# A change to a kernel

A Trainium2 kernel in raw Bass. Each change is traced through the code before it is run; then its result is given, and at the end why.

## The inputs

From the reference program:

~~~python
kernel_name = 'mk_recurrent_d1_jaxref_r4_da2846'
_drawn_inputs = setup_inputs
def setup_inputs(seed: int=0):
    np.random.seed(seed)
    _w = jnp.asarray
    def _L0_attn_setup():
        import jax, jax.numpy as jnp
        import numpy as np
        D_IN = 512
        D_OUT = 512
        NUM_HEADS = 16
        HEAD_DIM = D_OUT // NUM_HEADS
        BLOCK_SIZE = 512
        BATCH = 4
        key = jax.random.key(seed)
        k_x, k_q, k_k, k_v, k_o = jax.random.split(key, 5)
        scale = 1.0 / np.sqrt(D_IN)
        return {'x': jax.random.normal(k_x, (BATCH, BLOCK_SIZE, D_IN), dtype=jnp.float32), 'Wq': jax.random.normal(k_q, (D_OUT, D_IN), dtype=jnp.float32) * scale, 'Wk': jax.random.normal(k_k, (D_OUT, D_IN), dtype=jnp.float32) * scale, 'Wv': jax.random.normal(k_v, (D_OUT, D_IN), dtype=jnp.float32) * scale, 'Wo': jax.random.normal(k_o, (D_OUT, D_OUT), dtype=jnp.float32) * scale}
    _L0_attn_in = _L0_attn_setup()
    def _L0_ffn_setup():
        import jax, jax.numpy as jnp
        import numpy as np
        B, S, D, H = (4, 512, 512, 2048)
        def fwht(x):
            orig_shape = x.shape
            n = orig_shape[-1]
            x = x.reshape(-1, n)
            h = 1
            while h < n:
                xb = x.reshape(-1, n // (2 * h), 2, h)
                a = xb[:, :, 0, :]
                b = xb[:, :, 1, :]
                x = jnp.stack([a + b, a - b], axis=2).reshape(-1, n)
                h *= 2
            scale = jnp.asarray(1.0 / np.sqrt(n), dtype=x.dtype)
            return (x * scale).reshape(orig_shape)
        key = jax.random.key(seed)
        kx, k1, k2, k3 = jax.random.split(key, 4)
        x = jax.random.normal(kx, (B, S, D), dtype=jnp.float32)
        W1 = jax.random.normal(k1, (H, D), dtype=jnp.float32) * (1.0 / np.sqrt(D))
        W2 = jax.random.normal(k2, (D, H), dtype=jnp.float32) * (1.0 / np.sqrt(H))
        W3 = jax.random.normal(k3, (H, D), dtype=jnp.float32) * (1.0 / np.sqrt(D))
        return {'x': x, 'W1': W1, 'W2': W2, 'W3': W3}
    _L0_ffn_in = _L0_ffn_setup()
    _d = {'L0_attn_x': _L0_attn_in['x'], 'L0_attn_Wq': _L0_attn_in['Wq'], 'L0_attn_Wk': _L0_attn_in['Wk'], 'L0_attn_Wv': _L0_attn_in['Wv'], 'L0_attn_Wo': _L0_attn_in['Wo'], 'L0_ffn_W1': _L0_ffn_in['W1'], 'L0_ffn_W2': _L0_ffn_in['W2'], 'L0_ffn_W3': _L0_ffn_in['W3']}
    _x0 = _d['L0_attn_x']
    _d['L0_attn_x'] = jax.random.normal(jax.random.fold_in(jax.random.key(seed), 1), (2, 1024, 512), dtype=_x0.dtype)
    del _x0
    return _d
def setup_inputs(seed=0):
    import zlib
    import numpy as np
    out = dict(_drawn_inputs(seed))
    spreads = {}
    factors = {}
    for name, (base, spread) in spreads.items():
        noise = np.random.default_rng([zlib.crc32(name.encode()), seed]).standard_normal(out[name].shape)
        drawn = base * np.exp(spread * noise) if base else spread * noise
        out[name] = jnp.asarray(drawn.astype(out[name].dtype))
    for name, factor in factors.items():
        out[name] = (out[name] * factor).astype(out[name].dtype)
    return out
~~~

## The kernel

This version passes the check below. Parts that the changes do not touch are left out, as marked.

~~~python
import concourse.bass as bass
from concourse import mybir
from contextlib import ExitStack
import itertools
F32 = mybir.dt.float32
F32R = mybir.dt.float32r
F16 = mybir.dt.float16
BF16 = mybir.dt.bfloat16
ALU = mybir.AluOpType
ACT = mybir.ActivationFunctionType
AX = mybir.AxisListType
P = 128
B, S, D = 2, 1024, 512
HID = 2048
NH, DH = 16, 32
KT = D // P
JT = HID // P
NT = S // P
W = 512
NC = S // W
TPC = W // P
SCALE = float(DH) ** -0.5
EPS = 1e-5
ONES_AFTER = [3, 4, 5]
X_TOP = 2048.0
W2_SCALE = 0.5 * float(HID) ** -0.5
MASKED = -1e38
VC = 66
VN = 2 * DH + 1
STACK = 3 * DH
STACK_LOADS = 3 * 16
QK_STORES = 2 * 16
STEPS = [(c, k) for c in range(NC) for k in range(TPC * (c + 1))]
NS = len(STEPS)
MAX_ORDER = [7, 0, 5, 1, 6, 2, 4, 3]
NE = 4
SLOTS = NH * NS
DRAIN = 6
CT_AT = 0
FFN_PRE = 8
MAX_AT = [-3, -2, -1, 0, 1, 3, 4, 5]
FIRST_MAX_AT = [None, None, 0, 1, 2, 3, 4, 5]
MT_AT = 7
V_TOP = 1024.0
LOWEST = -3e38
CTX_AT = [7, 10, 15]
COPY_AT = [8, 4]
SQUARES_AT = 11
SCALE_AT, HIGH_AT = [1, 2], [2, 3]
WO_AT = [1, 2, 7, 9]
WV_ABS_AFTER = {5: (0, 1), 6: (2, 3)}
BOUND_AFTER = 9
WV_AT = {10: (0, 1), 11: (2, 3)}
MAX_BEFORE = {1: [0], 2: [1, 2], 3: [3, 4], 4: [5, 6], 5: [7]}
MT_BEFORE = 7
NB = 4
GROUPS = 4
LAST_SLAB_AT = 4
GMM = 3 * KT
FFN_SHARE = [4, 5, 4, 3, 5, 3, 4, 4, 4, 3, 5, 4]
X_PARTS = [(0, 1), (1, 2), (2, 3), (3, 4), (4, 6), (6, 8)]
XT_AFTER = {4: (4,), 5: (5,), 6: (6, 7)}
X16_AFTER = {2: (0,), 3: (1,), 4: (2, 3), 7: (6, 7), 8: (4,), 9: (5,)}
X16_ORDER = [t for g in sorted(X16_AFTER) for t in X16_AFTER[g]]
SCAN_AFTER = {10: (1,), 13: (2, 3)}
SQUARES_AFTER = {8: (0,), 13: (1,)}
SQUARES_OF_V = {4: (2,), 5: (3,)}
SCAN_FIRST, SCAN_GROUP = 4, 2
SPLIT_WK_AFTER, ROOT_AFTER = 1, 2
BUSY_FIRST, BUSY_LAST = 42, 6
STATS_AT = [(0, 1), (1, 1)]
NORM_AT = [(1, 0), (2, 0)]
FFN_ALL = NH * GROUPS * GMM
def ffn_upto(g):
    even, last = SLOTS - NS, SLOTS + 2
    if g < even:
        return FFN_PRE + (g + 1) // NS * GROUPS * GMM + sum(FFN_SHARE[:(g + 1) % NS])
    done = FFN_PRE + even * GROUPS * GMM // NS
    return min(FFN_ALL, done + (FFN_ALL - done) * (g + 1 - even) // (last + 1 - even))
def ffn_slot(i):
    return next(g for g in range(-1, SLOTS + DRAIN) if ffn_upto(g) > i)
def build(nc, x, wq, wk, wv, wo, w1w3, w2, hadamard, out):
    qk_parts = nc.dram_tensor("qk_parts", [4, D, S], F32R, kind="Internal").ap()
    w2b_dram = nc.dram_tensor("w2_butterflied", [JT, P, D], F32, kind="Internal").ap()
    g_dram = nc.dram_tensor("w2_transformed", [2, P, JT, D], F32R, kind="Internal").ap()
    ctx = ExitStack()
    with ctx:
        def sb(name, shape, dt, stack=ctx):
            return stack.enter_context(nc.sbuf_tensor(name, shape, dt))
        def bank(name, banks=1):
            return ctx.enter_context(nc.psum_tensor(name, [P, banks, W], F32))
        def sem(name):
            return ctx.enter_context(nc.semaphore(name))
# ... lines 94 to 117 left out
        with ExitStack() as r:
            qk_st = [sb(f"qk_st{i}", [P, 2, S], F32R, r) for i in (1, 2)]
        wo_hi = sb("wo_hi", [P, KT, D], F32R)
        wo_lo = sb("wo_lo", [P, KT, D], F32R)
        with ExitStack() as r:
            widths = [min(W, (c + 1) * W - k * P) for c, k in STEPS]
# ... lines 124 to 155 left out
        g_hi, g_lo = [sb("g_hi0", [P, JT // 2, D], F32R)], [sb("g_lo0", [P, JT // 2, D], F32R)]
        ct_hi = [sb(f"ct_hi{i}", [P, KT, P], F32R) for i in range(2)]
        ct_lo = [sb(f"ct_lo{i}", [P, KT, P], F32R) for i in range(2)]
        g_hi.append(sb("g_hi1", [P, JT // 2, D], F32R))
        g_lo.append(sb("g_lo1", [P, JT // 2, D], F32R))
# ... lines 161 to 164 left out
        F = [bank("f0"), bank("f1")]
        SB = [bank("s0"), bank("s1")]
        M = bank("m", 2)
        X = bank("xs")
        O = bank("o")
# ... lines 170 to 200 left out
        ffn_ps, tanh_done, gate_done, hidden_done = (
            sem(n) for n in ("ffn_ps", "tanh_done", "gate_done", "hidden_done"))
        ct_ps, ct_hi_done, ct_lo_done, attn_ps, attn_done = (
            sem(n) for n in ("ct_ps", "ct_hi_done", "ct_lo_done", "attn_ps", "attn_done"))
        w2_hi, w2_lo = ([v[:].rearrange("p k c -> p (k c)")[:, i * D:(i + 1) * D] for i in range(2)]
                        for v in (h_hi[1], h_lo[1]))
# ... lines 207 to 219 left out
        NQ = 2 * KT
        def split_no(b, i):
            return b * NQ + i
        raw = [*stage, w13[:, 0, :], w13[:, 1, :]]
        def weights_loaded(b, i):
            return (b * len(range(i % 5, NQ, 5)) + i // 5 + 1) * 16
        def begin_at_one(e, *counters):
            for s in counters:
                e.sem_inc(s, 1)
        def after(e, s, count):
            if count > 0:
                e.wait_ge(s, count)
        ENGINES = 5
        def end_phase(e, n):
            e.drain().then_inc(phase_done, 1)
            e.wait_ge(phase_done, ENGINES * n)
        QK_GROUPS = ([(c, m, o) for c in range(NC - 1) for m in range(2) for o in range(KT)]
                     + [(NC - 1, m, o) for o in range(KT) for m in range(2)])
        NQK = len(QK_GROUPS)
        NG = NQK + NT
        FIRST_HEAD_GROUP = NQK - 2 * KT + 1
        FIRST_STACK = FIRST_HEAD_GROUP + 2
        def group_bank(g):
            return (F[0], O if g < NQK else SB[0], X if g < NQK else O, F[1])[g % 4][:, 0, :]
        def xt_bank(t):
            return (SB[0][:, 0, :], SB[1][:, 0, :], M[:, 0, :], M[:, 1, :])[t % 4]
        def w13_sum_bank(n):
            return X[:, 0, W - len(scan_groups[n]):W]
        scan_groups = [range(1), range(1, SCAN_FIRST)] + [range(t, t + SCAN_GROUP) for t in range(SCAN_FIRST, NH, SCAN_GROUP)]
        SUM_PLAN = {-1: 1, **{scan_groups[n][-1] - SCAN_FIRST + 1: n for n in range(2, len(scan_groups))}}
        def scan_tile(t):
            if t < SCAN_FIRST:
                return (w13[:], stages[:, 0:2, :], wv_raw[:, 0:2, :], wv_raw[:, 2:4, :])[t]
            return scan[:]
        def tiles_of(n):
            return slice(scan_groups[n][0], scan_groups[n][-1] + 1)
        def scale_steps(t):
            return 5 * next(n + 1 for n, tiles in enumerate(scan_groups) if t in tiles)
        def x16_no(b, t):
            return b * NT + X16_ORDER.index(t) + 1
        def score_cols(c, k):
            need, end = max(c * W, k * P), (c + 1) * W
            return min(need, end - 2 * P), need, end
        def max_parts(t):
            half = (t + 1) * P // 2
            if t >= TPC:
                return M[:].rearrange("p b w -> p (b w)")[:, W - half:W + half], [(0, half), (half, 2 * half)]
            return X[:, 0, 0:(t + 1) * P], [(0, (t + 1) * P)]
        def masked_by_matmul(n):
            return 0 < n < NH
        def ct_bank(t):
            return (X[:, 0, :], M[:, 1, :])[t] if t < 2 else SB[t % 2][:, 0, :]
        def had_bank(a):
            return (X, O)[a % 2][:, 0, :]
        def diagonal(s):
            c, k = STEPS[s]
            return k - c * TPC if k >= c * TPC else None
        def stacks_loaded(n):
            b, j = divmod(n, NH)
            return (b * len(range(j % 3, NH, 3)) + j // 3 + 1) * STACK_LOADS
        def load_stack(sp, n):
            for part, of in enumerate((slice(0, 3, 2), slice(0, 4, 3), slice(1, 3))):
                sp.dma_start(qk_st[n % NH % 3][part * DH:(part + 1) * DH].bitcast(F32),
                             qk_parts[of, n % NH * DH:(n % NH + 1) * DH, :].rearrange("w d s -> d w s").bitcast(F32)
                             ).then_inc(stack_in[n % NH % 3], 16)
        def masks_before(n, s):
            return n * NT + sum(diagonal(i) is not None for i in range(s))
        def hidden_part(n, c):
            return hidden[:, n % NH:n % NH + 1, c * W:(c + 1) * W]
        def max_slots(j):
            return [max(0, at + NS * (j - 1)) for at in MAX_AT] if j > 1 else FIRST_MAX_AT
        MAX_PLAN = {}
        for j in range(1, NH):
            for r, at in enumerate(max_slots(j)):
                if at is not None:
                    MAX_PLAN.setdefault(at, []).append((j, r))
        CTX_PLAN = {}
        for q in range(0, SLOTS, TPC):
            at = min(q // NS * NS + CTX_AT[q % NS // TPC], SLOTS + 2)
            CTX_PLAN.setdefault(at, []).append((q, q + TPC))
        MT_PLAN = {NS * (j - 1) + MT_AT: j for j in range(1, NH)}
        WO_PLAN = {SLOTS - NS + at: kt for kt, at in enumerate(WO_AT)}
        GROUP_PLAN = {}
# ... lines 303 to 307 left out
        def _(sp):
            begin_at_one(sp, *y_stored)
            def load_weight(b, i):
                if i >= 5:
                    sp.wait_ge(split_lo, split_no(b, i) - 4)
                sp.dma_start(raw[i % 5], (wq, wk)[i // KT][i % KT * P:(i % KT + 1) * P, :]
                             ).then_inc(weight_in[i % 5], 16)
            def load_first(b):
                xv = x[b].rearrange("(t p) d -> p t d", p=P)
                def load_part(i):
                    at = slice(*X_PARTS[i])
                    sp.dma_start(xb[:, at, :], xv[:, at, :]).then_inc(x_loaded[i], 16)
# ... lines 320 to 328 left out
            def load_slab(s):
                if s >= 2:
                    sp.wait_ge(wht_stored, (s - 1) * 16)
                sp.dma_start(wht_in[s % 2][:], w2[:, :, s * P:(s + 1) * P].rearrange("a p d -> p a d")
                             ).then_inc(wht_loaded[s % 2], 16)
            def store_slab(s):
                sp.wait_ge(wht_step, (s + 1) * 16)
                sp.dma_start(w2b_dram[:, :, s * P:(s + 1) * P].rearrange("a p d -> p a d"), wht_in[s % 2][:]
                             ).then_inc(wht_stored, 16)
            SLABS = {9: (store_slab, 0), 12: (load_slab, 2), 15: (store_slab, 1)}
            def project(b):
                for i in range(5 if b == 0 else NQ - 1, NQ):
                    load_weight(b, i)
                if b > 0:
# ... lines 343 to 371 left out
            def scan_w13(t):
                if t > SCAN_FIRST:
                    sp.wait_ge(w13_sum, t)
                elif t == 1:
                    sp.wait_ge(split_lo, NQ)
                elif t == 2:
                    sp.wait_ge(wv_lo_done, KT)
                sp.dma_start(scan_tile(t), w1w3[t]).then_inc(scan_in[t % 3], 16)
            def load_w13(n):
                after(sp, w13_lo_done, 4 * n)
                after(sp, wo_lo_done, n // NH * KT)
                if n % NH == 0:
                    sp.wait_ge(split_lo, split_no(n // NH, 5))
                sp.dma_start(w13[:], w1w3[n % NH]).then_inc(w13_in, 16)
            def store_maxima(n):
                sp.wait_ge(m_lo_done, n + 1)
                for row, part in ((STACK, m_hi), (STACK + 1, m_lo)):
                    sp.dma_start(q_st[n % NH % 3][row:row + 1, :].rearrange("o (t p) -> o t p", p=P).bitcast(F32),
                                 part[:].bitcast(F32)).then_inc(m_in, 16)
            def heads(b):
# ... lines 392 to 408 left out
                for half in range(2):
                    after(sp, wo_lo_done, b * KT + 2 * half if half else 0)
                    sp.dma_start(w13[:], wo[half * 2 * P:(half + 1) * 2 * P, :].rearrange("(k p) d -> p k d", p=P)
                                 ).then_inc(wo_in, 16)
# ... lines 413 to 420 left out
            def load_w2b(a):
                sp.dma_start(raw[a % 5], w2b_dram[a]).then_inc(w2_in[a % 5], 16)
            def tail(b):
                if b == 0:
                    for a in range(0, JT, 2):
# ... lines 426 to 430 left out
                        for part, src in ((0, g_hi), (1, g_lo)):
                            sp.dma_start(g_dram[part, :, a:a + 2, :].bitcast(F32), src[half][:, at:at + 2, :].bitcast(F32)
                                         ).then_inc(g_stored, 16)
                else:
                    sp.wait_ge(g_stored, JT * 16)
                    sp.wait_ge(pv_done, B * NH * NS)
# ... lines 437 to 441 left out
                def load_x(t, i):
                    sp.dma_start(x_in[i][:], x[b, bass.ds(t * P, P), :]).then_inc(x_again[i], 16)
                def store_y(tp, i):
                    sp.wait_ge(y_done[i], tp + (b * NT // 2 + 1))
                    sp.dma_start(out[b, bass.ds((tp * 2 + i) * P, P), :], y[i][:]).then_inc(y_stored[i], 16)
# ... lines 447 to 473 left out
        def _(pool):
# ... lines 475 to 485 left out
            def slab_step(s, st, half, part):
                if s == D // P - 1:
                    src, dst = (wht_in[1], wht_in[0]) if st % 2 == 0 else (wht_in[0], wht_in[1])
                elif s == 2 and st >= 2:
                    src, dst = (wht_in[0], wht_in[1]) if st % 2 == 0 else (wht_in[1], wht_in[0])
                else:
                    src, dst = (wht_in[s % 2], wht_mid) if st % 2 == 0 else (wht_mid, wht_in[s % 2])
                h = 1 << st
                sv = src[:].rearrange("p (g two h) d -> p g two (h d)", two=2, h=h)
# ... lines 495 to 504 left out
                if n > 1:
                    at = (slice(None), slice(part * n // 2, (part + 1) * n // 2))
                    o, a, c = dv[at][:, :, half, :], sv[at][:, :, 0, :], sv[at][:, :, 1, :]
                else:
                    at = slice(part * h * P // 2, (part + 1) * h * P // 2)
                    o, a, c = dv[:, :, half, at], sv[:, :, 0, at], sv[:, :, 1, at]
                pool.tensor_tensor(o, a, c, ALU.subtract if half else ALU.add).then_inc(wht_step, 1)
            def transform_slab(s, stages=4):
                for st in range(stages):
                    for half in range(2):
                        for part in range(2):
                            slab_step(s, st, half, part)
            def mask(q):
                pool.wait_ge(exp_done, q + 1)
                pool.sem_inc(mask_begun, 1)
                e = expd[q % NE][:, 0:P]
                pool.affine_select(out=e, in_=e, compare_op=ALU.is_ge, fill=0.0, base=0, pattern=[[1, P]],
                                   channel_multiplier=-1).then_inc(mask_done, 1)
            def w13_low(n, piece):
                pool.wait_ge(w13_hi_done, 2 * n + piece // 2 + 1)
                at = (slice(None), piece // 2, slice(piece % 2 * (D // 2), (piece % 2 + 1) * (D // 2)))
                pool.wait_ge(w13_scaled, 2 * n + piece // 2 + 1)
                pool.tensor_tensor(w13_lo[n % 2][at], w13[at], w13_hi[n % 2][at], ALU.subtract
                                   ).then_inc(w13_lo_done, 1)
            def combine(n, c):
                pool.wait_ge(o_copied, n * NC + c + 1)
                pool.tensor_tensor(o_sb[c][:, :, 0:DH], o_sb[c][:, :, 0:DH], o_sb[c][:, :, DH:2 * DH], ALU.add
                                   ).then_inc(sum_done, 1)
                pool.wait_ge(rden_done, n * NC + c + 1)
                pool.wait_ge(sum_done, n * NC + c + 1)
                j = n % NH
                pool.tensor_tensor(ctx_nat[:, c * TPC:(c + 1) * TPC, j * DH:(j + 1) * DH], o_sb[c][:, :, 0:DH],
                                   rden[c][:].unsqueeze(2).broadcast_to([P, TPC, DH]), ALU.mult
                                   ).then_inc(ctx_done, 1)
            late = iter([(st, half, part) for st in range(2, 4) for half in range(2) for part in range(2)])
            def late_steps(count):
                for st, half, part in itertools.islice(late, count):
                    slab_step(2, st, half, part)
# ... lines 543 to 582 left out
        def _(act):
            def split_weight(b, i):
                act.wait_ge(weight_in[i % 5], weights_loaded(b, i))
                act.activation(w_hi[i // KT][:, i % KT, :], raw[i % 5], ACT.Copy).then_inc(split_hi, 1)
            def split_wv(b, kt):
                act.wait_ge(wv_scaled, b * KT + kt + 1)
                act.activation(w_hi[2][:, kt, :], wv_raw[:, kt, :], ACT.Copy).then_inc(wv_hi_done, 1)
            def root(b, half):
                c = slice(half * TPC, (half + 1) * TPC)
                act.wait_ge(var_done, 2 * b + half + 1)
                act.activation(std[:, c], var[:, c], ACT.Sqrt).then_inc(sqrt_done, 1)
            def xt(b, t):
                act.wait_ge(xt_ps, b * NT + t + 1)
                if b > 0 and t == 0:
                    act.wait_ge(h_used[0], 1 + b * NT)
                act.activation(xt_hi[:, :, t * P:(t + 1) * P], xt_bank(t).rearrange("p (k c) -> p k c", k=KT),
                               ACT.Copy).then_inc(xt_hi_done, 1)
            def x16(b, t):
                act.wait_ge(xt_lo_done, b * NT + t + 1)
                act.activation(x16_hi[:, :, t * P:(t + 1) * P], xt_bank(t).rearrange("p (k c) -> p k c", k=KT),
                               ACT.Copy, scale=X_TOP).then_inc(x16_hi_done, 1)
            def project(b):
                def qk(g):
                    act.wait_ge(proj_ps, b * NG + g + 1)
                    if b > 0 or g >= NB:
                        act.wait_ge(qk_stored[g % NB], (b * NQK + g) // NB * QK_STORES)
                    act.activation(qk_hi[g % NB][:], group_bank(g), ACT.Copy,
                                   scale=SCALE if QK_GROUPS[g][1] == 0 else 1.0).then_inc(proj_hi_done, 1)
                if b == 0:
                    root(b, 0)
# ... lines 613 to 652 left out
            def scale_w13(n, m):
                act.wait_ge(w13_in, (n + 1) * 16)
                if n < NH:
                    act.wait_ge(w13_scale_step, scale_steps(n))
                act.activation(w13[:, m, :], w13[:, m, :], ACT.Copy, scale=w13_scale[:, n % NH:n % NH + 1]
                               ).then_inc(w13_scaled, 1)
            def exp(q):
                c, k = STEPS[q % NS]
                start, need, end = score_cols(c, k)
                act.wait_ge(scores_ps, q + 1)
                after(act, p_lo_done, q - NE + 1)
                act.activation(expd[q % NE][:, 0:end - need], SB[q % 2][:, 0, need - start:end - start],
                               ACT.Exp).then_inc(exp_done, 1)
            def probs_hi(q):
                n, s = divmod(q, NS)
                _, need, end = score_cols(*STEPS[s])
                act.wait_ge(exp_done, q + 1)
                if diagonal(s) is not None:
                    act.wait_ge(mask_done, masks_before(n, s) + 1)
                after(act, pv_done, q - NS + 1)
                act.activation(p_hi[s][:], expd[q % NE][:, 0:end - need], ACT.Copy
                               ).then_inc(p_hi_done, 1)
            def copy_o(n, c):
                act.wait_ge(pv_done, n * NS + (NS if c else TPC))
                after(act, ctx_done, (n - 1) * NC + c + 1)
                act.activation(o_sb[c][:], O[:, 0, 0:TPC * VN].rearrange("p (t v) -> p t v", v=VN), ACT.Copy
                               ).then_inc(o_copied, 1)
            def tanh(n, c):
                act.wait_ge(ffn_ps, n * GROUPS + 2 * c + 1)
                if n == 3 * KT and c == 0:
                    act.wait_ge(wht_step, D // P * 16)
                if n == 3 * KT + 2 and c == 0:
                    act.wait_ge(wht_stored, D // P * 16)
                after(act, w13_scale_step, scale_steps(n) if n < NH else 0)
                act.activation(hidden_part(n, c), F[0][:], ACT.Tanh, scale=w13_half[:, n % NH:n % NH + 1]).then_inc(tanh_done, 1)
            def w13_squares(n):
                if n == 0:
                    act.wait_ge(w13_in, 16)
                else:
                    act.wait_ge(scan_in[n % 3], (n + 2) // 3 * 16)
                act.wait_ge(ssq_ready, 1)
                act.activation(scan_tile(n) if n else w13_hi[0][:], scan_tile(n), ACT.Square,
                               accum_out=w13_ssq[:, n:n + 1]).then_inc(w13_sum, 1)
            def w13_high(n, m):
                after(act, ffn_ps, (n - 1) * GROUPS)
                act.wait_ge(w13_scaled, 2 * n + m + 1)
                act.activation(w13_hi[n % 2][:, m, :], w13[:, m, :], ACT.Copy).then_inc(w13_hi_done, 1)
            def maxima_hi(n):
                act.wait_ge(mt_ps, n + 1)
                if n - 1 in SUM_PLAN:
                    act.wait_ge(w13_sum_ps, SUM_PLAN[n - 1] + 1)
                after(act, m_in, n * 32)
                act.activation(m_hi[:], X[0:NT, 0, 0:P], ACT.Copy, scale=-1.0).then_inc(m_hi_done, 1)
            def heads(b):
# ... lines 707 to 709 left out
                for i in range(NB):
                    act.wait_ge(qk_stored[i], (b + 1) * (NQK // NB) * QK_STORES)
                for g in range(SLOTS + DRAIN):
                    j, s = divmod(g, NS)
                    if s == COPY_AT[0] and j < NH:
                        copy_o(n0 + j, 0)
                    if s == COPY_AT[1] and j > 0:
                        copy_o(n0 + j - 1, 1)
                    if g < SLOTS:
                        exp(n0 * NS + g)
                    if 1 <= g <= SLOTS:
                        probs_hi(n0 * NS + g - 1)
                    for jf, c, m in GROUP_PLAN.get(g - 1, []):
# ... lines 723 to 731 left out
                    if g - 1 in MT_PLAN:
                        maxima_hi(n0 + MT_PLAN[g - 1])
                    if 0 <= g - SLOTS - CT_AT - 1 < 2:
                        ct_high(b, g - SLOTS - CT_AT - 1)
            def ct_high(b, t):
                act.wait_ge(ct_ps, b * NT + t + 1)
                if t >= 2:
                    act.wait_ge(attn_ps, b * NT + t - 1)
                act.activation(ct_hi[t % 2][:], ct_bank(t).rearrange("p (k c) -> p k c", k=KT),
                               ACT.Copy).then_inc(ct_hi_done, 1)
            def tail(b):
                def hidden_hi(t, halves=(0, 1)):
                    for i in halves:
                        act.wait_ge(h_used[i], 1 + t + b * NT)
                        act.activation(h_hi[i][:], hidden[:, i * (JT // 2):(i + 1) * (JT // 2), bass.ds(t * P, P)],
                                       ACT.Copy).then_inc(h_hi_done[i], 1)
                def w2_high(a):
                    act.wait_ge(w2_in[a % 5], (a // 5 + 1) * 16)
                    if a >= 2:
                        act.wait_ge(had_ps, a - 1)
                    act.activation(w2_hi[a % 2], raw[a % 5], ACT.Copy).then_inc(w2_hi_done, 1)
                def attn_copy(t):
                    act.wait_ge(attn_ps, b * NT + t + 1)
                    act.activation(ctx_nat[:, t, :], M[:, t % 2, :], ACT.Copy).then_inc(attn_done, 1)
# ... lines 756 to 775 left out
                def gate(tp, i):
                    act.wait_ge(h_used[1], 1 + tp * 2 + (i + 1 + b * NT))
                    act.wait_ge(y_stored[i], 1 + (tp + b * NT // 2) * 16)
                    act.activation(y[i][:], F[i][:, 0, :], ACT.Tanh, scale=0.5).then_inc(silu_t, 1)
# ... lines 780 to 802 left out
        def _(dve):
            begin_at_one(dve, *silu_a)
            def split_weight(b, i):
                dve.wait_ge(split_hi, split_no(b, i) + 1)
                hi, lo = w_hi[i // KT], w_lo[i // KT]
                dve.tensor_tensor(lo[:, i % KT, :], raw[i % 5], hi[:, i % KT, :].bitcast(F32),
                                  ALU.subtract).then_inc(split_lo, 1)
            def wv_absolute(kt):
                if kt == 0:
                    dve.wait_ge(wv_in, 16)
                w = wv_raw[:, kt, :]
                dve.scalar_tensor_tensor(w_lo[2][:, kt, :], w, -1.0, w, ALU.mult, ALU.max).then_inc(wv_abs, 1)
            def scale_of_v(step):
                bits = v_scale[:].bitcast(mybir.dt.int32)
                if step == 0:
                    dve.wait_ge(bound_ps, KT)
                    dve.tensor_scalar(v_scale[:], M[:, 0, :], 1e-30, 2.0 / V_TOP, ALU.max, ALU.mult
                                      ).then_inc(v_scale_step, 1)
                elif step == 1:
                    dve.wait_ge(v_scale_step, 1)
                    dve.tensor_scalar(bits, bits, 0x7F800000, 0x7F800000, ALU.bitwise_and, ALU.bitwise_xor
                                      ).then_inc(v_scale_step, 1)
                else:
                    dve.wait_ge(unscale_ps, 1)
                    dve.reciprocal(v_unscale[:], M[:, 1, :].rearrange("p (k c) -> p k c", k=KT)[:, :, 0]
                                   ).then_inc(unscale_done, 1)
            def scale_wv(b, kt):
                dve.wait_ge(v_scale_step, 2)
                dve.wait_ge(wv_in, (b + 1) * 16)
                dve.tensor_tensor(wv_raw[:, kt, :], wv_raw[:, kt, :], v_scale[:], ALU.mult).then_inc(wv_scaled, 1)
            def split_wv(b, kt):
                dve.wait_ge(wv_hi_done, b * KT + kt + 1)
                dve.tensor_tensor(w_lo[2][:, kt, :], wv_raw[:, kt, :], w_hi[2][:, kt, :].bitcast(F32),
                                  ALU.subtract).then_inc(wv_lo_done, 1)
            def statistics(b, half):
                for t in range(half * TPC, (half + 1) * TPC):
                    for i, (first, _) in enumerate(X_PARTS):
                        if first == t:
                            dve.wait_ge(x_loaded[i], (b + 1) * 16)
                    dve.bn_stats(stats[:, t, :], xb[:, t, :]).then_inc(stats_done, 1)
# ... lines 843 to 862 left out
            def xt(b, t):
                dve.wait_ge(xt_hi_done, b * NT + t + 1)
                at = (slice(None), slice(None), slice(t * P, (t + 1) * P))
                dve.tensor_tensor(xt_lo[at], xt_bank(t).rearrange("p (k c) -> p k c", k=KT),
                                  xt_hi[at].bitcast(F32), ALU.subtract).then_inc(xt_lo_done, 1)
            def x16(b, t):
                dve.wait_ge(x16_hi_done, x16_no(b, t))
                at = (slice(None), slice(None), slice(t * P, (t + 1) * P))
                dve.scalar_tensor_tensor(x16_lo[at], xt_bank(t).rearrange("p (k c) -> p k c", k=KT), X_TOP,
                                         x16_hi[at], ALU.mult, ALU.subtract).then_inc(x16_lo_done, 1)
# ... lines 873 to 888 left out
            def project(b):
                def qk(g):
                    dve.wait_ge(proj_hi_done, b * NG + g + 1)
                    ps, hi = group_bank(g), qk_hi[g % NB][:].bitcast(F32)
                    dve.scalar_tensor_tensor(qk_lo[g % NB][:], ps, SCALE if QK_GROUPS[g][1] == 0 else 1.0, hi,
                                             ALU.mult, ALU.subtract).then_inc(proj_lo_done, 1)
                if b == 0:
# ... lines 896 to 959 left out
            def maxima_lo(n):
                dve.wait_ge(m_hi_done, n + 1)
                dve.scalar_tensor_tensor(m_lo[:], X[0:NT, 0, 0:P], -1.0, m_hi[:].bitcast(F32), ALU.mult,
                                         ALU.subtract).then_inc(m_lo_done, 1)
            def probs_lo(q):
                s = q % NS
                _, need, end = score_cols(*STEPS[s])
                dve.wait_ge(p_hi_done, q + 1)
                dve.tensor_tensor(p_lo[s][:], expd[q % NE][:, 0:end - need], p_hi[s][:], ALU.subtract
                                  ).then_inc(p_lo_done, 1)
            def split_wo(b, kt):
                if kt == 0:
                    dve.wait_ge(scores_ps, (b * NH + NH - 1) * NS)
                dve.wait_ge(wo_in, (b * 2 + kt // 2 + 1) * 16)
                dve.tensor_scalar(wo_hi[:, kt, :], w13[:, kt % 2, :], v_unscale[:, kt:kt + 1], None, ALU.mult
                                  ).then_inc(wo_hi_done, 1)
                dve.wait_ge(wo_hi_done, b * KT + kt + 1)
                dve.scalar_tensor_tensor(wo_lo[:, kt, :], w13[:, kt % 2, :], v_unscale[:, kt:kt + 1],
                                         wo_hi[:, kt, :].bitcast(F32), ALU.mult, ALU.subtract
                                         ).then_inc(wo_lo_done, 1)
            def denominators(n, c):
                dve.wait_ge(o_copied, n * NC + c + 1)
                dve.reciprocal(rden[c][:], o_sb[c][:, :, 2 * DH]).then_inc(rden_done, 1)
            def gate(n, c):
                dve.wait_ge(tanh_done, n * NC + c + 1)
                dve.scalar_tensor_tensor(hidden_part(n, c), hidden_part(n, c), 1.0, F[0][:], ALU.add, ALU.mult
                                         ).then_inc(gate_done, 1)
            def hide(n, c):
                dve.wait_ge(gate_done, n * NC + c + 1)
                dve.wait_ge(ffn_ps, n * GROUPS + 2 * c + 2)
                after(dve, w13_scale_step, scale_steps(n) if n < NH else 0)
                dve.scalar_tensor_tensor(hidden_part(n, c), hidden_part(n, c), w13_unscale[:, n % NH:n % NH + 1],
                                         F[1][:], ALU.mult, ALU.mult).then_inc(hidden_done, 1)
            def heads(b):
                n0 = b * NH
                for g in range(SLOTS + DRAIN):
                    j, s = divmod(g, NS)
                    for jm, r in MAX_PLAN.get(g - 1, []):
                        maxima(n0 + jm, r)
                    if 1 <= g <= SLOTS:
                        probs_lo(n0 * NS + g - 1)
                    if s == COPY_AT[0] and j < NH:
# ... lines 1002 to 1004 left out
                    for jf, c, m in GROUP_PLAN.get(g - 1, []):
                        if m == 0:
                            gate(n0 + jf, c)
                        else:
                            hide(n0 + jf, c)
                    if g - 1 in WO_PLAN:
                        split_wo(b, WO_PLAN[g - 1])
                    if g - 1 in MT_PLAN:
                        maxima_lo(n0 + MT_PLAN[g - 1])
                        if b == 0 and MT_PLAN[g - 1] - 1 in SUM_PLAN:
                            scale_of_w13(SUM_PLAN[MT_PLAN[g - 1] - 1])
                    if 0 <= g - SLOTS - CT_AT - 1 < 2:
                        ct_low(b, g - SLOTS - CT_AT - 1)
            def ct_low(b, t):
                dve.wait_ge(ct_hi_done, b * NT + t + 1)
                dve.tensor_tensor(ct_lo[t % 2][:], ct_bank(t).rearrange("p (k c) -> p k c", k=KT),
                                  ct_hi[t % 2][:].bitcast(F32), ALU.subtract).then_inc(ct_lo_done, 1)
            def tail(b):
                def hidden_lo(t, halves=(0, 1)):
                    for i in halves:
                        dve.wait_ge(h_hi_done[i], t + (b * NT + 1))
                        dve.tensor_tensor(h_lo[i][:],
                                          hidden[:, i * (JT // 2):(i + 1) * (JT // 2), bass.ds(t * P, P)],
                                          h_hi[i][:].bitcast(F32), ALU.subtract).then_inc(h_lo_done[i], 1)
                def w2_low(a):
                    dve.wait_ge(w2_hi_done, a + 1)
                    if a >= 2:
                        dve.wait_ge(had_ps, a - 1)
                    dve.tensor_tensor(w2_lo[a % 2], raw[a % 5], w2_hi[a % 2].bitcast(F32), ALU.subtract
                                      ).then_inc(w2_lo_done, 1)
# ... lines 1035 to 1076 left out
                    for i in range(KT):
                        split_weight(b + 1, i)
                    for t in range(TPC):
                        xt(b + 1, t)
                finish(NT // 2 - 1, 1)
            dve.wait_ge(const_ready, 6)
            for b in range(B):
                project(b)
                heads(b)
                tail(b)
            end_phase(dve, 1)
        @block.tensor
        def _(pe):
            begin_at_one(pe, *h_used)
            def three(o, a_hi, a_lo, b_hi, b_lo, first, last):
                pe.matmul(o, a_hi, b_hi, start=first, stop=False)
                pe.matmul(o, a_hi, b_lo, start=False, stop=False)
                return pe.matmul(o, a_lo, b_hi, start=False, stop=last)
            def transpose_xn(b, t):
                pe.wait_ge(xn_done, b * NT + t + 1)
                if t >= 4:
                    pe.wait_ge(x16_lo_done, x16_no(b, t - 4))
                for kt in range(KT):
                    mm = pe.transpose(xt_bank(t)[:, kt * P:(kt + 1) * P], xb[:, t, kt * P:(kt + 1) * P],
                                      ident[:])
                mm.then_inc(xt_ps, 1)
            def keep_busy(times):
                for _ in range(times):
                    pe.transpose(F[1][:, 0, 0:P], ident[:], ident[:])
            def project(b):
                def first_groups():
                    def products(g, p):
                        r = QK_GROUPS[g][2]
                        w, v = (w_hi, w_hi, w_lo)[p][0], (xt_hi, xt_lo, xt_hi)[p]
                        for kt in range(KT):
                            if g == 0 and p == 0:
                                pe.wait_ge(split_hi, split_no(b, kt) + 1)
                            if g == 0 and p == 2:
                                pe.wait_ge(split_lo, split_no(b, kt) + 1)
                            mm = pe.matmul(group_bank(g), w[:, kt, r * P:(r + 1) * P], v[:, kt, 0:W],
                                           start=p == 0 and kt == 0, stop=p == 2 and kt == KT - 1)
                        return mm
                    if b > 0:
                        pe.wait_ge(silu_a[0], 1 + b * (NT // 2))
                    pe.wait_ge(xt_hi_done, b * NT + TPC)
                    products(0, 0)
                    pe.wait_ge(xt_lo_done, b * NT + TPC)
                    products(0, 1)
                    products(1, 0)
                    products(1, 1)
                    products(0, 2).then_inc(proj_ps, 1)
                    products(1, 2).then_inc(proj_ps, 1)
                def group(g):
                    if g >= 4:
                        pe.wait_ge(proj_lo_done, b * NG + g - 3)
                    elif b > 0 and g == 3:
                        pe.wait_ge(silu_a[1], 1 + b * (NT // 2))
                    o = group_bank(g)
                    if g < NQK:
                        c, m, r = QK_GROUPS[g]
                        pe.wait_ge(xt_lo_done, b * NT + (c + 1) * TPC)
                        pe.wait_ge(split_lo, split_no(b, (m + 1) * KT))
                    else:
                        t, m = g - NQK, 2
                        pe.wait_ge(wv_lo_done, (b + 1) * KT)
                    for kt in range(KT):
                        if g < NQK:
                            a = [w[m][:, kt, r * P:(r + 1) * P] for w in (w_hi, w_lo)]
                            v = [xt[:, kt, c * W:(c + 1) * W] for xt in (xt_hi, xt_lo)]
                        else:
                            a = [xt[:, kt, t * P:(t + 1) * P] for xt in (xt_hi, xt_lo)]
                            v = [w[m][:, kt, :] for w in (w_hi, w_lo)]
                        mm = three(o, *a, *v, kt == 0, kt == KT - 1)
                    mm.then_inc(proj_ps, 1)
                if b == 0:
                    keep_busy(BUSY_FIRST)
                    for t in range(TPC):
                        transpose_xn(b, t)
                    keep_busy(BUSY_LAST)
                first_groups()
                for g in range(2, NG):
                    if g - NQK in MAX_BEFORE:
                        pe.wait_ge(proj_lo_done, b * NG + NQK)
                        pe.wait_ge(unscale_done, 1)
                        for r in MAX_BEFORE[g - NQK]:
                            maxima(b * NH, r)
                    if g - NQK == MT_BEFORE:
                        transpose_maxima(b * NH)
                        if b == 0:
                            sum_of_squares(1)
                    group(g)
                    for t in XT_AFTER.get(g, ()):
                        transpose_xn(b, t)
                    if b == 0 and g == BOUND_AFTER:
                        bound_of_v()
                    if b == 0 and g == 3 * KT:
                        transpose_v_scale()
                    if b == 0 and g == NQK:
                        pe.wait_ge(proj_lo_done, NQK - 1)
                        sum_of_squares(0)
                for r in range(FIRST_MAX_AT.count(None)):
                    maxima(b * NH + 1, r)
                pe.wait_ge(proj_lo_done, (b + 1) * NG - 3)
                ffn(b * NH, 0, FFN_PRE)
            def bound_of_v():
                pe.wait_ge(ones_ready, 2)
                pe.wait_ge(xt_lo_done, NT)
                pe.wait_ge(x16_lo_done, x16_no(0, 6))
                for kt in range(KT):
                    pe.wait_ge(wv_abs, kt + 1)
                    pe.matmul(M[:, 0, :], ones_r[:], w_lo[2][:, kt, :], start=kt == 0, stop=kt == KT - 1
                              ).then_inc(bound_ps, 1)
            def transpose_v_scale():
                pe.wait_ge(v_scale_step, 2)
                pe.wait_ge(x16_lo_done, x16_no(0, 7))
                for kt in range(KT):
                    mm = pe.transpose(M[:, 1, kt * P:(kt + 1) * P], v_scale[:, kt * P:(kt + 1) * P], ident[:])
                mm.then_inc(unscale_ps, 1)
            def sum_of_squares(n):
                pe.wait_ge(w13_sum, scan_groups[n][-1] + 1)
                pe.matmul(w13_sum_bank(n), ones_r[:].bitcast(F32), w13_ssq[:, tiles_of(n)], start=True, stop=True
                          ).then_inc(w13_sum_ps, 1)
            def maxima(n, r):
                t, q, k = MAX_ORDER[r], q_st[n % NH % 3], k_st[n % NH % 3]
                if r == 0:
                    pe.wait_ge(stack_in[n % NH % 3], stacks_loaded(n))
                if r == 1:
                    after(pe, m_lo_done, n)
                else:
                    after(pe, max_done, n * NT + r - 1)
                if r == 1 and n == 0:
                    pe.wait_ge(w13_scale_step, 1)
                if r == 1 and n - 2 in SUM_PLAN:
                    pe.wait_ge(w13_scale_step, 5 * SUM_PLAN[n - 2] + 1)
                bank, parts = max_parts(t) if t else (X[:, 0, 0:2 * P], [(0, 2 * P)])
                for at, end in parts:
                    mm = pe.matmul(bank[:, at:end], q[0:STACK, t * P:(t + 1) * P], k[0:STACK, at:end],
                                   start=True, stop=True)
                if masked_by_matmul(n):
                    mm = pe.matmul(bank[:, t * P:(t + 1) * P], ident_b[:], causal[:, S - P:S], start=False, stop=True,
                                   skip_group_check=True)
                mm.then_inc(max_ps, 1)
            def transpose_maxima(n):
                pe.wait_ge(max_done, (n + 1) * NT)
                pe.transpose(X[0:NT, 0, 0:P], mx[n % 2][:], ident[:]).then_inc(mt_ps, 1)
            def scores(q):
                n, s = divmod(q, NS)
                c, k = STEPS[s]
                start, _, end = score_cols(c, k)
                if s == 0:
                    pe.wait_ge(m_in, (n + 1) * 32)
                after(pe, exp_done, q - 1)
                pe.matmul(SB[q % 2][:, 0, 0:end - start], k_st[n % NH % 3][0:STACK + 2, k * P:(k + 1) * P],
                          q_st[n % NH % 3][0:STACK + 2, start:end], start=True, stop=True).then_inc(scores_ps, 1)
            def context(q):
                n, s = divmod(q, NS)
                c, k = STEPS[s]
                _, need, end = score_cols(c, k)
                if s == 0 and n % NH == 0:
                    pe.wait_ge(proj_lo_done, (n // NH + 1) * NG)
                if k == 0:
                    after(pe, o_copied, n * NC + c)
                pe.wait_ge(p_lo_done, q + 1)
                v = vparts[:, k, n % NH, 0:VN]
                for t in range(need // P, end // P):
                    at = t * P - need
                    first = (t - c * TPC) * VN
                    pe.matmul(O[:, 0, first:first + VN], p_hi[s][:, at:at + P], v, start=k == 0 and t == c * TPC, stop=False,
                              skip_group_check=True)
                    mm = pe.matmul(O[:, 0, first + DH:first + VN], p_lo[s][:, at:at + P], v[:, DH:VN], start=False,
                                   stop=t == k,
                                   skip_group_check=True)
                mm.then_inc(pv_done, 1)
            def ffn(n, first, end):
                for i in range(first, end):
                    g, k = divmod(i, GMM)
                    c, m = divmod(g, 2)
                    kt, p = divmod(k, 3)
                    if i == 0:
                        pe.wait_ge(w13_lo_done, 4 * (n + 1))
                    if g == 1 and k == 0 and n % NH == 0:
                        pe.wait_ge(proj_lo_done, (n // NH + 1) * NG)
                    if k == 0:
                        after(pe, hidden_done if m else gate_done, n * NC + c)
                    w = (w13_hi, w13_hi, w13_lo)[p][n % 2][:, m, kt * P:(kt + 1) * P]
                    v = (x16_hi, x16_lo, x16_hi)[p][:, kt, c * W:(c + 1) * W]
                    mm = pe.matmul(F[m][:, 0, :], w, v, start=k == 0, stop=k == GMM - 1)
                    if k == GMM - 1:
                        mm.then_inc(ffn_ps, 1)
            def heads(b):
                n0 = b * NH
                pe.wait_ge(ones_ready, 4 * (b + 1) + 1)
                pe.wait_ge(proj_lo_done, (b + 1) * NG - 2)
                def some_ffn(at, upto):
                    while at < upto:
                        j, i = divmod(at, GROUPS * GMM)
                        end = min(GROUPS * GMM, i + upto - at)
                        ffn(n0 + j, i, end)
                        at += end - i
                for g in range(SLOTS + DRAIN):
                    if g < SLOTS and g % 2 == 0:
                        scores(n0 * NS + g)
                        scores(n0 * NS + g + 1)
                    at = ffn_upto(g - 1)
                    kept = 1 if (g in CTX_PLAN or b == 0 and g in MAX_PLAN) and g < SLOTS else 0
                    some_ffn(at, ffn_upto(g) - kept)
                    for jm, r in MAX_PLAN.get(g, []):
                        maxima(n0 + jm, r)
                    for first, end in CTX_PLAN.get(g, []):
                        for q in range(first, end):
                            context(n0 * NS + q)
                    if g in MT_PLAN:
                        transpose_maxima(n0 + MT_PLAN[g])
                        if b == 0 and MT_PLAN[g] - 1 in SUM_PLAN:
                            sum_of_squares(SUM_PLAN[MT_PLAN[g] - 1])
                    some_ffn(ffn_upto(g) - kept, ffn_upto(g))
                    if g == SLOTS + CT_AT:
                        pe.wait_ge(ctx_done, (n0 + NH - 1) * NC + 1)
                        pe.wait_ge(max_done, (n0 + NH) * NT)
                        pe.wait_ge(m_lo_done, n0 + NH)
                        for t in range(2):
                            transpose_ctx(b, t)
            def transpose_ctx(b, t):
                if t == 2:
                    pe.wait_ge(exp_done, (b + 1) * NH * NS)
                if t >= 4:
                    pe.wait_ge(ct_lo_done, b * NT + t - 1)
                if t == TPC:
                    pe.wait_ge(ctx_done, (b + 1) * NH * NC)
                for kt in range(KT):
                    mm = pe.transpose(ct_bank(t)[:, kt * P:(kt + 1) * P],
                                      ctx_nat[:, t, kt * P:(kt + 1) * P], ident[:])
                mm.then_inc(ct_ps, 1)
            def tail(b):
                def hadamard_128(a):
                    if a == 0:
                        pe.wait_ge(had_ready, 1)
                    if a == 1:
                        pe.wait_ge(o_copied, NH * NC)
                    pe.wait_ge(w2_lo_done, a + 1)
                    if a >= 2:
                        pe.wait_ge(g_lo_done, a - 1)
                    pe.matmul(had_bank(a), had_r[:], w2_hi[a % 2], start=True, stop=False)
                    pe.matmul(had_bank(a), had_r[:], w2_lo[a % 2], start=False, stop=True
                              ).then_inc(had_ps, 1)
                def attention_out(t):
                    if t == 0:
                        pe.wait_ge(wo_lo_done, (b + 1) * KT)
                    pe.wait_ge(ct_lo_done, b * NT + t + 1)
                    if t >= 2:
                        pe.wait_ge(attn_done, b * NT + t - 1)
                    for kt in range(KT):
                        mm = three(M[:, t % 2, :], ct_hi[t % 2][:, kt, :], ct_lo[t % 2][:, kt, :],
                                   wo_hi[:, kt, :], wo_lo[:, kt, :], kt == 0, kt == KT - 1)
                    mm.then_inc(attn_ps, 1)
                for t in range(NT):
                    attention_out(t)
                    if t + 2 < NT:
                        transpose_ctx(b, t + 2)
                    if b == 0:
                        hadamard_128(2 * t)
                        hadamard_128(2 * t + 1)
                def down(tp, i):
                    t = tp * 2 + i
                    pe.wait_ge(silu_a[i], 1 + tp + b * NT // 2)
                    for h in range(2):
                        pe.wait_ge(h_lo_done[h], t + (b * NT + 1))
                        if b == 0 and t == 0:
                            pe.wait_ge(g_lo_done, (h + 1) * (JT // 2))
                        if b > 0 and t == 0:
                            pe.wait_ge(g_in[h], 32)
                        for k in range(JT // 2):
                            j = h * (JT // 2) + k
                            mm = three(F[i][:, 0, :], h_hi[h][:, k, :], h_lo[h][:, k, :], g_hi[h][:, k, :],
                                       g_lo[h][:, k, :], j == 0, j == JT - 1)
                        mm.then_inc(h_used[h], 1)
                pe.wait_ge(hidden_done, (b + 1) * NH * NC)
                for tp in range(NT // 2):
                    for i in range(2):
                        if b + 1 < B and tp * 2 + i == NT - 1:
                            pe.wait_ge(attn_done, (b + 1) * NT)
                            for t in range(TPC):
                                transpose_xn(b + 1, t)
                        down(tp, i)
            pe.wait_ge(const_ready, 6)
            for b in range(B):
                project(b)
                heads(b)
                tail(b)
            end_phase(pe, 1)
def kernel(L0_attn_x, L0_attn_Wq, L0_attn_Wk, L0_attn_Wv, L0_attn_Wo, L0_ffn_W1, L0_ffn_W2, L0_ffn_W3):
    import numpy as np
    import concourse.bacc as bacc
    from concourse.bass_utils import run_bass_kernel_spmd
    def tiles(w):
        w = np.asarray(w).reshape(JT, P, KT, P)
        return np.ascontiguousarray(w.transpose(0, 3, 2, 1)).reshape(JT, P, D)
    sylvester = np.ones((1, 1), np.float32)
    while sylvester.shape[0] < P:
        sylvester = np.block([[sylvester, sylvester], [sylvester, -sylvester]])
    arrays = {
        "x": np.ascontiguousarray(L0_attn_x),
        "wq": np.ascontiguousarray(np.asarray(L0_attn_Wq).T),
        "wk": np.ascontiguousarray(np.asarray(L0_attn_Wk).T),
        "wv": np.ascontiguousarray(np.asarray(L0_attn_Wv).T),
        "wo": np.ascontiguousarray(np.asarray(L0_attn_Wo).T),
        "w1w3": np.ascontiguousarray(np.stack([tiles(L0_ffn_W1), tiles(L0_ffn_W3)], axis=2)),
        "w2": np.ascontiguousarray(np.asarray(L0_ffn_W2).T).reshape(JT, P, D),
        "hadamard": np.ascontiguousarray(sylvester),
    }
    nc = bacc.Bacc("TRN2", target_bir_lowering=False, num_devices=1)
    args = [nc.dram_tensor(n, a.shape, mybir.dt.from_np(a.dtype), kind="ExternalInput").ap()
            for n, a in arrays.items()]
    out = nc.dram_tensor("out", (B, S, D), F32, kind="ExternalOutput").ap()
    build(nc, *args, out)
    r = run_bass_kernel_spmd(nc, [arrays], core_ids=[0])
    return r.results[0]["out"]
~~~

## The check

Each version is built for the chip and then run in the instruction-level simulator with its race detector on. The run must end, and the outputs must be finite and agree with the reference within bounds. A version can fail by a data race, a semaphore race, a deadlock, NaN or inf, wrong values, a read of memory that it has not written, or a refusal by the build. The simulator fills memory that was never written with NaN and refuses most reads of bytes that still belong to an earlier tile.

## Change 1, to the kernel above

~~~diff
--- before.py
+++ after.py
@@ -1274,9 +1274,11 @@
                         ffn(n0 + j, i, end)
                         at += end - i
                 for g in range(SLOTS + DRAIN):
-                    if g < SLOTS and g % 2 == 0:
+                    if g < SLOTS - 2 and g % 2 == 0:
                         scores(n0 * NS + g)
                         scores(n0 * NS + g + 1)
+                    elif SLOTS - 2 <= g < SLOTS:
+                        scores(n0 * NS + g)
                     at = ffn_upto(g - 1)
                     kept = 1 if (g in CTX_PLAN or b == 0 and g in MAX_PLAN) and g < SLOTS else 0
                     some_ffn(at, ffn_upto(g) - kept)
@@ -1322,12 +1324,21 @@
                 def attention_out(t):
                     if t == 0:
                         pe.wait_ge(wo_lo_done, (b + 1) * KT)
-                    pe.wait_ge(ct_lo_done, b * NT + t + 1)
+                    if t == 0:
+                        pe.wait_ge(ct_hi_done, b * NT + 1)
+                    else:
+                        pe.wait_ge(ct_lo_done, b * NT + t + 1)
                     if t >= 2:
                         pe.wait_ge(attn_done, b * NT + t - 1)
                     for kt in range(KT):
-                        mm = three(M[:, t % 2, :], ct_hi[t % 2][:, kt, :], ct_lo[t % 2][:, kt, :],
-                                   wo_hi[:, kt, :], wo_lo[:, kt, :], kt == 0, kt == KT - 1)
+                        for w in (wo_hi, wo_lo):
+                            pe.matmul(M[:, t % 2, :], ct_hi[t % 2][:, kt, :], w[:, kt, :],
+                                      start=kt == 0 and w is wo_hi, stop=False)
+                    if t == 0:
+                        pe.wait_ge(ct_lo_done, b * NT + 1)
+                    for kt in range(KT):
+                        mm = pe.matmul(M[:, t % 2, :], ct_lo[t % 2][:, kt, :], wo_hi[:, kt, :],
+                                       start=False, stop=kt == KT - 1)
                     mm.then_inc(attn_ps, 1)
                 for t in range(NT):
                     attention_out(t)
~~~

### Trace

1. The diff by hunk.
 - Hunk 1, PE `heads`: the pair `scores(g)`, `scores(g+1)` is kept for even g < SLOTS - 2. For the last two slots, one score is issued per slot. Touched: banks `SB[0]`, `SB[1]`, `scores_ps`, `exp_done`, `k_st`, `q_st`.
 - Hunk 2a, PE `attention_out`: for t == 0 the first wait becomes `ct_hi_done` ≥ b*NT + 1. Other t keep `ct_lo_done`.
 - Hunk 2b: `three` per kt becomes one loop of hi·hi and hi·lo over kt, a `ct_lo_done` wait for t == 0, then a loop of lo·hi. Touched: `M[:, t % 2, :]`, `ct_hi`, `ct_lo`, `wo_hi`, `wo_lo`, `attn_ps`.

2. Hunk 1, counts. STEPS has 4 entries for c=0 and 8 for c=1, so NS = 12 and SLOTS = 192. For g = 0 the pair is q = 0, 1; for g = 100 it is 100, 101; for g = 188 it is 188, 189. At g = 190 the first test fails and `elif SLOTS - 2 <= g < SLOTS` issues 190; at g = 191 it issues 191. Each q in 0..191 is issued once and in order, so `scores_ps` still means "scores 0..q done" at q + 1. For b = 1 the offset n0*NS = 192 is even, so parity is kept.

3. Hunk 1, bank reuse. Does score 191 overwrite something unread? It writes `SB[1]`, last written by q = 189 and read by `exp(189)`. `after(pe, exp_done, q - 1)` waits for 190, which is exps 0..189. The wait is unchanged, and issuing later cannot weaken it. The next user of SB is `transpose_ctx(b, 2)`, which waits for `exp_done` ≥ (b+1)*192. No race here.

4. Hunk 1, deadlock. Score 191 now stands behind all PE work of slot 190. Does any of that work need ACT's `exp(191)` or something ACT issues after it? ACT blocks in its iteration 191 at `act.wait_ge(scores_ps, q + 1)`, so everything PE waits for in slot 190 must come from ACT iterations up to 190, or from `copy_o` at the start of 191.
 - FFN: even = 180, last = 194, done = 8 + 180*48//12 = 728, FFN_ALL = 768. ffn_upto(189) = 728 + 400//15 = 754; ffn_upto(190) = 728 + 440//15 = 757. Slot 190 therefore issues i = 754, 755, 756.
 - i = 754, 755 finish group 62 (744..755) and have no wait, since k ≠ 0. i = 756 opens group 63: n = 15, c = 1, m = 1, k = 0, and waits for `hidden_done` ≥ 31, the hide of (15, 0).
 - That hide follows group 61, whose last product is i = 743. ffn_upto(184) = 728 + 200//15 = 741 and ffn_upto(185) = 744, so it is issued at slot 185. The builder lines of `GROUP_PLAN` are left out; the printed consumers use `GROUP_PLAN.get(g - 1, [])`, so a plan keyed by the completing slot puts the hide in DVE iteration 186. It needs `gate_done` for (15, 0), from group 60, which is earlier.
 Five slots of slack remain.

5. Slot 190's contexts. CTX_PLAN: q = 184 gives 180 + 10 = 190, and q = 188 gives min(195, 194) = 194. Slot 190 runs contexts 184..187, needing `p_lo_done` up to 188, which is DVE `probs_lo(187)` in iteration 188, after ACT `probs_hi(187)` in iteration 188. Context 184 has k = 0 and waits for `o_copied` ≥ 15*2 + 1, from `copy_o(15, 0)` in ACT iteration 188. That copy needs `pv_done` of contexts 180..183, issued at slot 187. None needs score 191.
 MAX_PLAN ends at 5 + 168 = 173 and MT_PLAN at 175, so slots 190 and 191 have no such work. No cycle arises from hunk 1.

6. Could the Pool or SP block? `mask` waits for `exp_done`, and its own consumer is `probs_hi`, which PE slot 190 does not require for q ≥ 188. The SP lines in `heads` are left out in part. PE in slot 190 needs no new load: w13 for n = 15 was demanded at i == 0 of that head, global index 720, which lies before slot 180.

7. Hunk 2a, `ct_hi[0]` before its read. The writer is ACT `ct_high(b, 0)`, `.then_inc(ct_hi_done, 1)`. Only that function increments it, in the order t = 0..7 of each b. For b = 0 the wait is 1, for b = 1 it is 9, and 8 are there from b = 0. The ninth increment is exactly `ct_high(1, 0)`. One engine increments and nothing clears, so no other increment can meet the wait early. `wo_hi` and `wo_lo` are covered by `wo_lo_done` ≥ (b+1)*KT, still first; each `wo_lo` write itself follows its `wo_hi_done`.

8. Does the earlier start bring a PSUM conflict? PE now writes `M[:, 0, :]` while DVE may run `ct_low(b, 0)`, reading `ct_bank(0)` = `X[:, 0, :]`, and while `ct_high(b, 1)` / `ct_low(b, 1)` read `M[:, 1, :]`. M is two banks of 512 fp32, so M0 and M1 are separate banks, and X is a third. The Trainium skill's PSUM page says collisions are per bank and quadrant, so these do not collide.
 The latest older readers of M0 are the maxima reductions, and slot SLOTS + CT_AT waits for `max_done` ≥ (n0 + NH)*NT before this point. M0's previous `attn_copy` readers are covered in the previous b by `pe.wait_ge(attn_done, (b + 1) * NT)`.

9. X after t = 0. `hadamard_128(0)` writes `had_bank(0)` = X, which `ct_low(0, 0)` reads. Did removing the first `ct_lo_done` wait uncover this? No: the same wait, `pe.wait_ge(ct_lo_done, b * NT + 1)`, now stands inside `attention_out(0)` before the lo loop, hence before the hadamard on the same queue.

10. Hunk 2b, accumulation. For t = 0, the first matmul is kt = 0, w = wo_hi: `kt == 0 and w is wo_hi` is True, and w is the same Python object as in the tuple. The next seven have start=False, then four lo·hi, the last with stop=True. That is 12 products, the same set as `three`. The start clears the bits of M0 only; no other matmul enters M0 within the function, so nothing resets the partial sum during the wait. Only the fp32 summation order changes.
 For t = 5 the bank is M1 and `attn_done` ≥ b*8 + 4 still precedes; t = 7 behaves the same. The operands and dtypes are those `three` passed, with the same slices.

11. Reuse of `ct_hi[0]` and `ct_lo[0]`. `ct_high(b, 2)` waits for `attn_ps` ≥ b*NT + 1, incremented by mm, the last lo matmul of t = 0. The skill's TensorE page says matmuls complete in program order, so all reads of `ct_hi[0]` are done by then. `ct_low(b, 2)` follows `ct_hi_done` ≥ b*NT + 3, so it is ordered too.

12. Progress of the split wait: DVE `ct_low(b, 0)` needs only `ct_hi_done`, and its iteration 193 precedes nothing that waits for `attn_ps` of t = 0. PE can block there without a cycle.

13. Weighing. No fault was found. The riskiest new access is the early write of M0 with `ct_hi[0]`, closed by `ct_hi_done` ≥ b*NT + 1 and the earlier `max_done` wait; the X reuse is closed by the moved `ct_lo_done` wait. What remains open is the left-out `GROUP_PLAN` body, with five slots of slack. The forecast is a pass.

Verdict before the run: it passes the check (chance of passing: 93 in 100).

### Result

The version passed the check. It also gave the right result on a Trainium2 chip.

## Why change 1 passed

A near version failed with a data race:

~~~text
PsumBankConflict: PSUM bank conflict (core 0): PE WRITE(m) and the earlier DVE READ(m) both use PSUM bank 5, partitions 0-31, and nothing orders them: the earlier instruction is DVE instruction #1329 and engine PE is only synchronized with DVE instructions through #1328.
Prior Instruction I-9096 : DVE TensorTensor wait:S[ct_hi_done]>=10 out=[dt.float32r@ct_lo1_set:[[512, 128], [1, 512]]] in=[dt.float32@m_set+512:[[1024, 128], [1, 512]], dt.float32@ct_hi1_set:[[512, 128], [1, 512]]] op=AluOpType.subtract  update:S[ct_lo_done]++1
[cut]
~~~

From that version to this one:

~~~diff
--- before.py
+++ after.py
@@ -1325,5 +1325,8 @@
                     if t == 0:
                         pe.wait_ge(wo_lo_done, (b + 1) * KT)
-                    pe.wait_ge(ct_hi_done, b * NT + t + 1)
+                    if t == 0:
+                        pe.wait_ge(ct_hi_done, b * NT + 1)
+                    else:
+                        pe.wait_ge(ct_lo_done, b * NT + t + 1)
                     if t >= 2:
                         pe.wait_ge(attn_done, b * NT + t - 1)
@@ -1332,5 +1335,6 @@
                             pe.matmul(M[:, t % 2, :], ct_hi[t % 2][:, kt, :], w[:, kt, :],
                                       start=kt == 0 and w is wo_hi, stop=False)
-                    pe.wait_ge(ct_lo_done, b * NT + t + 1)
+                    if t == 0:
+                        pe.wait_ge(ct_lo_done, b * NT + 1)
                     for kt in range(KT):
                         mm = pe.matmul(M[:, t % 2, :], ct_lo[t % 2][:, kt, :], wo_hi[:, kt, :],
~~~

The delicate place is the split `ct_lo_done` wait in `attention_out`. `M[:, t % 2, :]` is the output bank, while `ct_bank(t)` is `X` for t = 0, `M[:, 1, :]` for t = 1 and `SB` from t = 2. So t = 0 may start after `ct_hi_done`: `ct_low(b, 0)` reads X while PE writes M0. At t = 1 output and source are the same bank, and at b = 1 only `pe.wait_ge(ct_lo_done, b * NT + t + 1)` before the first matmul keeps PE behind `ct_low(b, 1)`.

The near version waited for `ct_hi_done` at every t. Its message fits: `ct_hi_done>=10` is b = 1, t = 1; the input is `m_set+512`, M1; PE had reached DVE #1328, one short of the reading #1329. At b = 0 `hadamard_128(1)` stands in between and waits for `w2_lo_done`, likely why b = 1 is reported.

The deciding rule, that two engines must not use one bank and quadrant unordered, is in the message and on the PSUM skill page. Hunk 1 holds because scores 190 and 191 keep their order and `exp_done` wait, and slot 190 needs nothing from `exp(191)`. The version also gave the right result on a chip.

The trace in hindsight. Step 8 decided it: X, M0 and M1 are separate banks. It did not say that `attention_out(1)` writes the very M1 that `ct_low(b, 1)` reads, which the kept else branch guards.

Step 4's "`copy_o` at the start of 191" is false: 191 has s = 11, and copies come at s = 8 and 4. Step 12's "precedes nothing that waits for `attn_ps` of t = 0" is false: `ct_low(b, 2)` comes later and waits for `ct_hi_done`, whose `ct_high(b, 2)` waits for `attn_ps` ≥ b*NT + 1. What matters is that nothing waited on before `ct_low(b, 0)` needs it.

Step 4 rested on the left-out `GROUP_PLAN` body, and step 6 on partly left-out SP lines; the pass settles both for deadlock in the simulator.

To carry over. When a wait is weakened for one trip of a loop whose banks change by index, compare for each trip the bank written with the bank the other engine is still reading.
